# A change to a kernel

A Trainium2 kernel in raw Bass. Each change is traced through the code before it is run; then its result is given, and at the end why.

## The inputs

From the reference program:

~~~python
kernel_name = 'mk_recurrent_d1_jaxref_r4_74a9dc'
~~~

The reference program's inputs, by name, type and shape:

~~~text
L0_attn_x: float32 [8, 512, 256]
L0_attn_Wq: float32 [256, 256]
L0_attn_bq: float32 [256]
L0_attn_Wdown: float32 [256, 64]
L0_attn_bdown: float32 [64]
L0_attn_Wup: float32 [64, 512]
L0_attn_bup: float32 [512]
L0_attn_Wout: float32 [256, 256]
L0_attn_bout: float32 [256]
L0_ffn_W_qkv: float32 [256, 768]
L0_ffn_b_qkv: float32 [768]
L0_ffn_W_gate: float32 [256, 8]
L0_ffn_b_gate: float32 [8]
L0_ffn_W_experts: float32 [8, 256, 256]
L0_ffn_b_experts: float32 [8, 256]
~~~

## The kernel

This version passes the check below. Parts that the changes do not touch are left out, as marked.

~~~python
from contextlib import ExitStack
import concourse.bass as bass
from concourse import mybir
ALU = mybir.AluOpType
ACT = mybir.ActivationFunctionType
AX = mybir.AxisListType.X
F32 = mybir.dt.float32
F32R = mybir.dt.float32r
BF16 = mybir.dt.bfloat16
U32 = mybir.dt.uint32
P = 128
EPS = 1e-5
SLOTS = 16
GROUP = 4
PRODUCTS = 6
Q_PARTS = (0, 0, 1, 1, 0, 2)
K_PARTS = (0, 1, 0, 1, 2, 0)
STACK_DMAS = 2 * PRODUCTS
QK_SLOT = {6: 0, 7: 1, 13: 2, 14: 3}
def wait(engine, semaphore, count):
    if not isinstance(count, int) or count > 0:
        engine.wait_ge(semaphore, count)
def wait_apart(engine, passed, semaphore, count):
    wait(engine, semaphore, count)
    if not isinstance(count, int):
        engine.sem_inc(passed, 1)
def front_bank_users(s, prev, body, nxt):
    early = late = None
    if s % 4 == 0 and body:
        early = "bias"
    if s % 4 == 1 and (prev if s == 1 else body):
        early = "attn"
    if s % 4 == 2 and (nxt if s == 14 else body):
        early = "max"
    if nxt:
        if s == 15:
            early = "latent"
        late = {2: "xT", 3: "xT", 4: "xT", 5: "xT", 6: "qk", 7: "qk", 9: "v", 10: "v", 11: "v", 12: "v",
                13: "qk", 14: "qk", 15: "gateT"}.get(s)
    return early, late
def build(nc, x, Wq, bq, Wdown, bdown, Wup, bup, Wout, bout, W_qkv, b_qkv, W_gate, b_gate, W_experts, b_experts, out):
    B, T, D = x.shape
    E = W_gate.shape[1]
    L = Wdown.shape[1]
    H = 16
    DH = D // H
    TILES = T // P
    CH = D // P
    HC = H // CH
    assert (TILES, CH, H, E, 2 * L, GROUP) == (4, 2, 16, 8, P, 4) and B % 2 == 0
    ROWS = PRODUCTS * DH + 3
    SCALE = float(DH) ** -0.5
    HALF = H * H * DH // 2
    STACKED = 16 * STACK_DMAS
    QK, VG, DD, MQ, EX, WO = 0, 512, 776, 904, 1160, 3208
    NW = WO + D
    pieces = [(QK, 512), (VG, D + E), (DD, 2 * L), (MQ, D)] + [(EX + 512 * e, 512) for e in range(E // 2)] + [(WO, D)]
    PIECE = {start: n + 1 for n, (start, _) in enumerate(pieces)}
    with ExitStack() as ctx:
        def sb(name, shape, dt=F32):
            return ctx.enter_context(nc.sbuf_tensor(name, shape, dt))
        def bank(name, shape):
            return ctx.enter_context(nc.psum_tensor(name, shape, F32))
        def sem(name):
            return ctx.enter_context(nc.semaphore(name))
# ... lines 66 to 86 left out
        bout_all = sb("bout_all", [P, D])
        x_in = sb("x_in", [P, TILES, D])
        x_fin = sb("x_fin", [P, 2, D])
        stats = sb("stats", [P, TILES, 6])
        meanvar = sb("meanvar", [P, TILES, 2])
        vareps = sb("vareps", [P, TILES])
        rstd = sb("rstd", [P, TILES])
        xT_hi = sb("xT_hi", [P, 2, CH, T], F32R)
        xT_lo = sb("xT_lo", [P, 2, CH, T], F32R)
# ... lines 96 to 131 left out
        th = sb("th", [P, 2, D])
        p1 = [bank(f"p1_{i}", [P, T]) for i in range(2)]
        p2 = [bank(f"p2_{i}", [P, T]) for i in range(2)]
        p_av = bank("p_av", [P, T])
        p_moe = bank("p_moe", [P, 2, D])
        p_mla = bank("p_mla", [P, 2 * D])
        p_front = bank("p_front", [P, T])
        names = """st_done max_scores_done av_done moe_done mq_done mkv_done moT_done wo_done xT_done qk_done v_done latent_done
            gateT_done bias_done maxT_done attnT_done
            exp_done part1_done part2_done xhi_done lat_hi_done gexp_done cT_done z_begun mexp_done mohi_done m1_done
            av_out tanh_done scaled_done whi_done
            max_done stats_done meanvar_done xn_done xlo_done rest_done v_out logits_out gmax_done gshift_done gsum_done grec_done
            gate_done top_done topi_done topf_done pick_done picks_done combine_done chi_done clo_done cparts_done
            lat_lo_done mrest_done m2_done m3_done arec_done attn_out mq_out mkv_out scores_reduced values_reduced mmax_done mshift_done msum_done
            mrec_done mo_out molo_done s_out g_done w_done wlo_done eblo_done av_zeroed
            score_products value_products moe_one moe_added ve_done rstd_done part3_done z_ready res_done consts_done ident_zeroed iota_done half_done ones_done
            x_loaded bup_done dve_passed pool_passed sp_passed vones_done eb_ready bias_loaded""".split()
        S = {n: sem(n) for n in names}
        w_loaded = [sem(f"w_loaded{n}") for n in range(len(pieces) + 2)]
        stacked = [sem("stacked0"), sem("stacked1")]
        mrows = [sem("mrows0"), sem("mrows1")]
        xfin_loaded = [sem("xfin_loaded0"), sem("xfin_loaded1")]
        stored = [sem("stored0"), sem("stored1")]
        x_v = x.rearrange("b (t p) d -> b p t d", p=P)
        out_v = out.rearrange("b (t p) d -> b p t d", p=P)
        block = ctx.enter_context(nc.Block())
        def weight_views(w, start, width):
            if start != QK:
                return [(w[:, :, start:start + width], stage[:, :, start:start + width])]
            return [(w[:, c, QK:QK + width].rearrange("p (k d h) -> p k d h", d=DH, h=HC),
                     stage[:, c, QK:QK + width].rearrange("p (k h d) -> p k d h", d=DH, h=HC)) for c in range(CH)]
        def up_views(to, src):
            src = src.rearrange("p (h r d) -> p r h d", r=2, d=DH)
            return [(to[:, 0:D].rearrange("p (h d) -> p h d", h=H), src[:, 0]),
                    (to[:, D:2 * D].rearrange("p (d h) -> p h d", h=H), src[:, 1])]
        def batches(engine, slot):
            for s in range(1, SLOTS):
                slot(-1, s, 1, False, False, True)
            for s in range(SLOTS):
                slot(0, s, 0, False, True, True)
            with engine.Fori(0, (B - 2) // 2) as i:
                for par in (1, 0):
                    for s in range(SLOTS):
                        slot(2 * i + (1 if par else 2), s, par, True, True, True)
            for s in range(SLOTS):
                slot(B - 1, s, 1, True, True, False)
            for s in range(8):
                slot(B, s, 0, True, False, False)
        def max_unit(b, s, body, nxt):
            there = body if s <= 9 else nxt
            return there, 16 * b + s + 6, ((s + 6) // 4) % 4, (s + 2) % 4
        @block.sync
        def _(sp):
            def sp_wait(semaphore, count):
                wait_apart(sp, S["sp_passed"], semaphore, count)
            def load_weights():
                sp.dma_start(x_in[:], x_v[0]).then_inc(S["x_loaded"], 16)
                for n, (start, width) in enumerate(pieces):
                    to = stage[:, :, start:start + width]
                    if start == QK:
                        srcs = [(to, W_qkv[:, 0:512])]
                    elif start == VG:
                        srcs = [(to[:, :, 0:D], W_qkv[:, 2 * D:3 * D]), (to[:, :, D:D + E], W_gate)]
                    elif start == DD:
                        srcs = [(to[:, :, 0:L], Wdown), (to[:, :, L:2 * L], Wdown)]
                    elif start == MQ:
                        srcs = [(to, Wq)]
                    elif start == WO:
                        srcs = [(to, Wout)]
                    else:
                        e = (start - EX) // D
                        srcs = [(to[:, :, 0:D], W_experts[e]), (to[:, :, D:2 * D], W_experts[e + 1])]
                    for dst, src in srcs:
                        sp.dma_start(dst, src.rearrange("(c p) n -> p c n", p=P)).then_inc(w_loaded[n], 16)
                    if start == QK:
                        for i in range(4):
                            src = b_qkv[(i % 2) * D + (i // 2) * P:][0:P].rearrange("(h d) -> d h", h=HC)
                            sp.dma_start(bqk[:, i:i + 1], src, allow_slow_non_contiguous=True).then_inc(S["bias_loaded"], 16)
                        for r in range(2):
                            sp.dma_start(bdd[L * r:L * r + L, :], bdown.rearrange("(a n) -> n a", a=1), allow_slow_non_contiguous=True).then_inc(S["bias_loaded"], 16)
                        for dst, src in ((bvg_all[:, 0:D], b_qkv[2 * D:3 * D]), (bvg_all[:, D:D + E], b_gate), (bq_all[:], bq),
                                         (rest[:], bup), (bout_all[:], bout)):
                            n_src = src.shape[0]
                            sp.dma_start(dst, src.rearrange("(a n) -> a n", a=1).broadcast_to([P, n_src])).then_inc(S["bias_loaded"], 16)
                for r in range(2):
                    sp.dma_start(up_stage[L * r:L * r + L, :], Wup).then_inc(w_loaded[-2], 16)
                for r in range(4):
                    sp.dma_start(eb_stage[E * r:E * r + E, :], b_experts).then_inc(w_loaded[-1], 16)
            def stack(c, b):
                sp_wait(S["part3_done"], 4 * b + 2 * c + 2)
                sp_wait(S["st_done"], 64 * b - (32 if c == 0 else 0))
                heads = slice(HC * c, HC * c + HC)
                for r in range(PRODUCTS):
                    for to, which, part in ((q_stack, 0, Q_PARTS[r]), (k_stack, 1, K_PARTS[r])):
                        sp.dma_start(to[DH * r:DH * r + DH, heads, :], parts[:, which, part, :]).then_inc(stacked[c], 16)
            def slot(b, s, par, prev, body, nxt):
                if s == 0 and nxt:
                    sp_wait(S["xT_done"], 4 * (b + 1))
                    sp.dma_start(x_in[:], x_v[b + 1]).then_inc(S["x_loaded"], 16)
                if s == 0 and body:
                    stack(1, b)
                if s == 8 and nxt:
                    stack(0, b + 1)
                if prev and 3 <= s <= 6:
                    t = s - 3
                    sp_wait(stored[t % 2], 16 * (2 * (b - 1) + t // 2))
                    sp.dma_start(x_fin[:, t % 2, :], x_v[b - 1][:, t, :]).then_inc(xfin_loaded[t % 2], 16)
                if s % 4 == 2 and (nxt if s == 14 else body):
                    g = (s // 4 + 1) % 4
                    n = 4 * b + s // 4 + 1
                    sp_wait(S["m3_done"], n + 1)
                    for r in range(3):
                        row = PRODUCTS * DH + r
                        sp.dma_start(q_stack[row:row + 1, GROUP * g:GROUP * g + GROUP, :], mparts[:, g % 2, r, :]).then_inc(mrows[g % 2], 16)
                if prev and 4 <= s <= 7:
                    t = s - 4
                    sp_wait(S["res_done"], 4 * (b - 1) + t + 1)
                    sp.dma_start(out_v[b - 1][:, t, :], x_fin[:, t % 2, :]).then_inc(stored[t % 2], 16)
            load_weights()
            sp.wait_ge(S["eblo_done"], 1)
            sp.dma_start(eb[2 * E:4 * E, :].bitcast(F32), eb_low[2 * E:4 * E, :].bitcast(F32)).then_inc(S["eb_ready"], 16)
            batches(sp, slot)
            for p in range(2):
                sp.wait_ge(stored[p], 16 * 2 * B)
        @block.tensor
        def _(pe):
            def front_bank_free(b, s, late, prev, body, nxt):
                at, name = s, front_bank_users(s, prev, body, nxt)[0] if late else None
                while at > 0 and not name:
                    at -= 1
                    name = next((user for user in reversed(front_bank_users(at, prev, body, nxt)) if user), None)
                if not name:
                    if isinstance(b, int) and b == -1:
# ... lines 265 to 282 left out
            def split_matmul(to, xs, ws, done=None):
                n = 0
                for c in range(CH):
                    for i, j in ((0, 0), (0, 1), (1, 0)):
                        last = pe.matmul(to, xs(c)[i], ws(c)[j], start=(n == 0), stop=(n == 3 * CH - 1))
                        n += 1
                last.then_inc(S[done], 1)
            def weights(start, width):
                return lambda c: (w_hi[:, c, start:start + width], w_lo[:, c, start:start + width])
            def x_tile(par, t):
                return lambda c: (xT_hi[:, par, c, P * t:P * t + P], xT_lo[:, par, c, P * t:P * t + P])
            def x_row(par):
                return lambda c: (xT_hi[:, par, c, :], xT_lo[:, par, c, :])
            def scores_t(b, g, kt, s, i):
                n = 64 * b + 4 * s + i
                wait(pe, S["exp_done"], n - 1)
                h = GROUP * g + i
                pe.matmul(p2[i % 2][:, :], k_stack[:, h, P * kt:P * kt + P], q_stack[:, h, :],
                          start=True, stop=True).then_inc(S["st_done"], 1)
            def max_scores(u, g, i, qt):
                wait(pe, S["max_done"], 4 * u + qt - 1)
                h = GROUP * g + i
                pe.matmul(p1[qt % 2][:, :], q_stack[0:PRODUCTS * DH, h, P * qt:P * qt + P], k_stack[0:PRODUCTS * DH, h, :],
                          start=True, stop=True).then_inc(S["max_scores_done"], 1)
            def front(b, s, par, name):
                b1, par1 = b + 1, 1 - par
                if name == "attn":
                    wait(pe, S["av_out"], 4 * b + s // 4)
                    for qt in range(TILES):
                        last = pe.transpose(p_front[:, P * qt:P * qt + P], av[:, P * qt:P * qt + P], ident[:])
                    last.then_inc(S["attnT_done"], 1)
                if name == "bias":
                    if s == 0:
                        wait(pe, S["cT_done"], b + 1)
                    t = s // 4
                    pe.matmul(p_front[:, 0:D], cT[:, P * t:P * t + P], eb[:], start=True, stop=True).then_inc(S["bias_done"], 1)
                if name == "max":
                    g = (s // 4 + 1) % 4
                    wait(pe, S["max_done"], 16 * (4 * b + s // 4 + 2))
                    pe.transpose(p_front[0:16, 0:P], negmax[:, g % 2, :], ident[:]).then_inc(S["maxT_done"], 1)
                if name == "xT":
                    t = s - 2
                    wait(pe, S["xn_done"], 4 * b1 + t + 1)
                    for c in range(CH):
                        last = pe.transpose(p_front[:, P * c:P * c + P], x_in[:, t, P * c:P * c + P], ident[:])
                    last.then_inc(S["xT_done"], 1)
                if name == "qk":
                    i = QK_SLOT[s]
                    start = QK + (i % 2) * D + (i // 2) * P
                    if i == 0:
                        wait(pe, S["xlo_done"], 4 * b1 + 4)
                        wait(pe, S["xhi_done"], 4 * b1 + 4)
                    split_matmul(p_front[:, :], weights(start, P), x_row(par1), "qk_done")
                if name == "v":
                    split_matmul(p_front[:, 0:D + E], x_tile(par1, s - 9), weights(VG, D + E), "v_done")
                if name == "latent":
                    split_matmul(p_front[:, :], weights(DD, 2 * L), x_row(par1), "latent_done")
                if name == "gateT":
                    wait(pe, S["cparts_done"], 2 * (b1 + 1))
                    for t in range(TILES):
                        last = pe.transpose(p_front[0:4 * E, P * t:P * t + P],
                                            c_parts[:, t, :, :].rearrange("p r e -> p (r e)"), ident[:])
                    last.then_inc(S["gateT_done"], 1)
            def mla_early(b, t, j, body):
                tile = 4 * b + t
                if j == 1:
                    wait(pe, S["mo_out"], tile - 1)
                    wait(pe, S["mkv_out"], tile + 1 if body else TILES * B)
                    for c in range(CH):
                        last = pe.transpose(p_mla[:, P * c:P * c + P], mo[:, P * c:P * c + P], ident[:])
                    last.then_inc(S["moT_done"], 1)
                if j == 2:
                    wait(pe, S["molo_done"], tile - 1)
                    wait(pe, S["mohi_done"], tile - 1)
                    split_matmul(p_mla[:, 0:D], lambda c: (moT_hi[:, c, :], moT_lo[:, c, :]), weights(WO, D), "wo_done")
            def values(b, s, par):
                t, j = ((s - 1) // 4) % 4, (s - 1) % 4
                wait(pe, S["exp_done"], 4 * (16 * b + s))
                if s == 1:
                    wait(pe, S["v_out"], 4 * b + 4)
                if j == 0:
                    wait(pe, S["av_out"], 4 * b + t)
                for i in range(GROUP):
                    last = pe.matmul(p_av[32 * i:32 * i + DH + 1, :], v_one[:, par, j, GROUP * t + i, :],
                                     probs[:, (s - 1) % 2, i, :], start=(j == 0), stop=(j == 3))
                last.then_inc(S["av_done"], 1)
            def slot(b, s, par, prev, body, nxt):
                t, j = s // 4, s % 4
                n = 16 * b + s
                tile = 4 * b + t
                there, u, mg, mi = max_unit(b, s, body, nxt)
                early, late = front_bank_users(s, prev, body, nxt)
                if there and mi == 0 and mg in (0, 2):
                    wait(pe, stacked[mg // 2], STACKED * (b + 1 + (1 if mg == 0 else 0)))
                if body:
                    if j == 0:
                        wait(pe, mrows[t % 2], 48 * (2 * b + t // 2 + 1))
                    if s == 0 and isinstance(b, int) and b == 0:
                        pe.wait_ge(S["wlo_done"], len(pieces) + 1)
                    scores_t(b, t, j, s, 0)
                    scores_t(b, t, j, s, 1)
                if j in (1, 2) and (prev if t <= 1 else body):
                    mla_early(b, t, j, body)
                if there:
                    max_scores(u, mg, mi, 0)
                    max_scores(u, mg, mi, 1)
                if prev if s == 0 else body:
                    values(b, s, 1 - par if s == 0 else par)
                if early:
                    front_bank_free(b, s, False, prev, body, nxt)
                    front(b, s, par, early)
                if body:
                    scores_t(b, t, j, s, 2)
                    scores_t(b, t, j, s, 3)
                if j == 0 and body:
                    wait(pe, S["mq_out"], tile + 1)
                    if s == 0:
                        wait(pe, S["lat_lo_done"], b + 1)
                    pe.matmul(p_mla[:, :], latent[:, P * t:P * t + P], up_hi[:], start=True, stop=False)
                    pe.matmul(p_mla[:, :], latent[:, P * t:P * t + P], up_lo[:], start=False, stop=True).then_inc(S["mkv_done"], 1)
                if there:
                    max_scores(u, mg, mi, 2)
                    max_scores(u, mg, mi, 3)
                if body:
                    wait(pe, S["scaled_done"], 2 * n)
                    split_matmul(p_moe[:].rearrange("p e f -> p (e f)"), x_tile(par, t), weights(EX + 512 * j, 512), "moe_done")
                if late:
                    front_bank_free(b, s, True, prev, body, nxt)
                    front(b, s, par, late)
                if j == 3 and (nxt if t == 3 else body):
                    wait(pe, S["s_out"], tile - 1)
                    split_matmul(p_mla[:, 0:D], x_tile(1 - par, 0) if t == 3 else x_tile(par, t + 1), weights(MQ, D), "mq_done")
            pe.wait_ge(S["consts_done"], 1)
            pe.wait_ge(S["wlo_done"], len(pieces) + 1)
            pe.wait_ge(S["eb_ready"], 16)
            pe.wait_ge(S["ones_done"], 1)
            pe.wait_ge(S["av_zeroed"], 1)
            pe.wait_ge(S["vones_done"], 2)
            batches(pe, slot)
        @block.scalar
        def _(act):
            def exponentials(b, s, par, i):
                n = 64 * b + 4 * s + i
                wait(act, S["st_done"], n + 1)
                if i == 0:
                    wait(act, S["av_done"], 16 * b + s - 1)
                act.activation(probs[:, s % 2, i, :], p2[i % 2][:, :], ACT.Exp, scale=SCALE).then_inc(S["exp_done"], 1)
            def front(b, s, par, name):
                b1, par1 = b + 1, 1 - par
                if name == "bias":
                    t = s // 4
                    wait(act, S["bias_done"], 4 * b + t + 1)
                    if s == 0:
                        wait(act, S["g_done"], 4 * (b - 1))
                    act.activation(z[:, par, t, :], p_front[:, 0:D], ACT.Copy).then_inc(S["z_begun"], 1)
                if name == "max":
                    g = (s // 4 + 1) % 4
                    n = 4 * b + s // 4 + 1
                    wait(act, S["maxT_done"], n + 1)
                    wait(act, mrows[g % 2], 48 * (2 * b + (s // 4 + 1) // 2))
                    act.activation(mparts[:, g % 2, 0, :], p_front[0:16, 0:P], ACT.Copy).then_inc(S["m1_done"], 1)
                if name == "xT":
                    t = s - 2
                    wait(act, S["xT_done"], 4 * b1 + t + 1)
                    if t == 0:
                        wait(act, S["moe_done"], 16 * b)
                        wait(act, S["mq_done"], 4 * b)
                    act.activation(xT_hi[:, par1, :, P * t:P * t + P], p_front[:, 0:D].rearrange("p (c n) -> p c n", c=CH),
                                   ACT.Copy).then_inc(S["xhi_done"], 1)
                if name == "qk":
                    i = QK_SLOT[s]
                    n = 4 * b1 + i
                    wait(act, S["qk_done"], n + 1)
                    if i >= 2:
                        wait(act, stacked[0], STACKED * (b1 + 1))
                    else:
                        wait(act, stacked[1], STACKED * b1)
                    act.activation(parts[:, i % 2, 0, :], p_front[:, :], ACT.Identity, bias=bqk[:, i:i + 1]).then_inc(S["part1_done"], 1)
                if name == "latent":
                    wait(act, S["latent_done"], b1 + 1)
                    wait(act, S["mkv_done"], 4 * b1)
                    act.activation(latent[:], p_front[:, :], ACT.Identity, bias=bdd[:, 0:1]).then_inc(S["lat_hi_done"], 1)
                if name == "gateT":
                    wait(act, S["gateT_done"], b1 + 1)
                    act.activation(cT[:], p_front[0:4 * E, :], ACT.Copy).then_inc(S["cT_done"], 1)
            def slot(b, s, par, prev, body, nxt):
                t, j = s // 4, s % 4
                n = 16 * b + s
                tile = 4 * b + t
                early, late = front_bank_users(s, prev, body, nxt)
                if body:
                    exponentials(b, s, par, 0)
                    exponentials(b, s, par, 1)
                if nxt and s - 1 in QK_SLOT:
                    i = QK_SLOT[s - 1]
                    wait(act, S["rest_done"], 4 * (b + 1) + i + 1)
                    act.activation(parts[:, i % 2, 1, :], rest[:], ACT.Copy).then_inc(S["part2_done"], 1)
                if j == 1 and (prev if t <= 1 else body):
                    wait(act, S["moT_done"], tile - 1)
                    wait(act, S["wo_done"], tile - 2)
                    act.activation(moT_hi[:], p_mla[:, 0:D].rearrange("p (c n) -> p c n", c=CH), ACT.Copy).then_inc(S["mohi_done"], 1)
                if j == 0 and (prev if t == 0 else body):
                    wait(act, S["av_done"], n)
                    wait(act, S["attnT_done"], 4 * b + t - 1)
                    act.activation(av[:], p_av[:, :], ACT.Copy).then_inc(S["av_out"], 1)
                if early:
                    front(b, s, par, early)
                if body:
                    exponentials(b, s, par, 2)
                    exponentials(b, s, par, 3)
                    wait(act, S["moe_done"], n + 1)
                    for k in range(2):
                        e = 2 * j + k
                        wait(act, S["moe_added" if k else "moe_one"], n)
                        act.activation(scaled[:, k, :], p_moe[:, k, :], ACT.Copy,
                                       scale=combine[:, par, t, e:e + 1]).then_inc(S["scaled_done"], 1)
                if j == 3 and body:
                    wait(act, S["mshift_done"], tile + 1)
                    act.activation(msc[:, t % 2], msc[:, t % 2], ACT.Exp, scale=SCALE).then_inc(S["mexp_done"], 1)
                if s == 13 and nxt:
                    wait(act, S["gshift_done"], b + 2)
                    act.activation(gate[:], gshift[:], ACT.Exp).then_inc(S["gexp_done"], 1)
                if prev and 4 <= s <= 7:
                    f = s - 4
                    wait(act, S["z_ready"], b)
                    wait(act, S["res_done"], 4 * (b - 1) + max(f - 1, 0))
                    act.activation(th[:, f % 2, :], z[:, 1 - par, f, :], ACT.Tanh, scale=0.5).then_inc(S["tanh_done"], 1)
                if late:
                    front(b, s, par, late)
            for n, (start, width) in enumerate(pieces):
                two = start in (VG, DD) or EX <= start < WO
                act.wait_ge(w_loaded[n], 32 if two else 16)
                for to, src in weight_views(w_hi, start, width):
                    last = act.activation(to, src, ACT.Copy)
                last.then_inc(S["whi_done"], 1)
            act.wait_ge(w_loaded[-2], 32)
            for to, src in up_views(up_hi[:], up_stage):
                last = act.activation(to, src, ACT.Copy)
            last.then_inc(S["whi_done"], 1)
            act.wait_ge(w_loaded[-1], 64)
            act.activation(eb[:], eb_stage, ACT.Copy).then_inc(S["whi_done"], 1)
            act.wait_ge(S["bias_loaded"], 16 * 11)
            for to, src in up_views(bup_all[:], rest[:]):
                last = act.activation(to, src, ACT.Copy)
            last.then_inc(S["bup_done"], 1)
            batches(act, slot)
        @block.vector
        def _(dve):
            def row_max(u, mg, mi, qt):
                wait(dve, S["max_scores_done"], 4 * u + qt + 1)
                if mi == 0 and qt == 0:
                    wait(dve, S["maxT_done"], front_group(u) - 1)
                dve.tensor_reduce(negmax[:, mg % 2, 4 * mi + qt:4 * mi + qt + 1], p1[qt % 2][:, :], AX, ALU.max,
                                  negate=True).then_inc(S["max_done"], 1)
            def front_group(u):
                return u // 4 if isinstance(u, int) else u_group[0]
            u_group = [0]
            def sum_scores(tile, m, lo):
                wait(dve, S["score_products"], 2 * tile + lo + 1)
                if lo == 0:
                    wait(dve, S["value_products"], 2 * tile - 2)
                dve.tensor_reduce(msc[:, m, 8 * lo:8 * lo + 8, :].rearrange("p h g -> p (h g)"),
                                  prod[:, 1 - lo, :].rearrange("p (a d) -> p a d", d=DH), AX, ALU.add).then_inc(S["scores_reduced"], 1)
            def sum_values(tile, lo):
                wait(dve, S["value_products"], 2 * tile + lo + 1)
                if lo == 0:
                    wait(dve, S["moT_done"], tile)
                dve.tensor_reduce(mo[:, P * lo:P * lo + P], prod[:, lo, :].rearrange("p (a g) -> p a g", g=H),
                                  AX, ALU.add).then_inc(S["values_reduced"], 1)
            def front(b, s, par, name):
                b1, par1 = b + 1, 1 - par
                if name == "attn":
                    n = 4 * b + s // 4
                    g = (s // 4 - 1) % 4
                    wait(dve, S["attnT_done"], n)
                    o4 = p_front[:, :].rearrange("p (q h r) -> p q h r", q=TILES, h=GROUP)
                    wait(dve, S["attn_out"], n - 1)
                    dve.reciprocal(arec[:], o4[:, :, :, DH]).then_inc(S["arec_done"], 1)
                    wait(dve, S["arec_done"], n)
                    if s == 5:
                        wait(dve, S["z_ready"], b)
                    dve.tensor_tensor(attn[:, :, GROUP * DH * g:GROUP * DH * (g + 1)].rearrange("p q (h d) -> p q h d", h=GROUP),
                                      o4[:, :, :, 0:DH], arec[:].unsqueeze(3).broadcast_to([P, TILES, GROUP, DH]),
                                      ALU.mult).then_inc(S["attn_out"], 1)
                if name == "max":
                    g = (s // 4 + 1) % 4
                    n = 4 * b + s // 4 + 1
                    wait(dve, S["m1_done"], n + 1)
                    wait(dve, S["m3_done"], n)
                    dve.tensor_tensor(mrest[:], p_front[0:16, 0:P], mparts[:, g % 2, 0, :], ALU.subtract).then_inc(S["mrest_done"], 1)
                    wait(dve, S["mrest_done"], n + 1)
                    dve.tensor_copy(mparts[:, g % 2, 1, :], mrest[:]).then_inc(S["m2_done"], 1)
                    wait(dve, S["m2_done"], n + 1)
                    dve.tensor_tensor(mparts[:, g % 2, 2, :], mrest[:], mparts[:, g % 2, 1, :], ALU.subtract).then_inc(S["m3_done"], 1)
                if name == "xT":
                    t = s - 2
                    wait(dve, S["xhi_done"], 4 * b1 + t + 1)
                    at = (slice(None), par1, slice(None), slice(P * t, P * t + P))
                    dve.tensor_tensor(xT_lo[at], p_front[:, 0:D].rearrange("p (c n) -> p c n", c=CH), xT_hi[at].bitcast(F32),
                                      ALU.subtract).then_inc(S["xlo_done"], 1)
                if name == "qk":
                    i = QK_SLOT[s]
                    n = 4 * b1 + i
                    wait(dve, S["part1_done"], n + 1)
                    wait(dve, S["part3_done"], n)
                    dve.scalar_tensor_tensor(out=rest[:], in0=p_front[:, :], scalar=bqk[:, i:i + 1], in1=parts[:, i % 2, 0, :],
                                             op0=ALU.add, op1=ALU.subtract).then_inc(S["rest_done"], 1)
                if name == "v":
                    t = s - 9
                    wait(dve, S["v_done"], 4 * b1 + t + 1)
                    if t == 0:
                        wait(dve, S["av_done"], 16 * b)
                        wait(dve, S["gshift_done"], b1)
                    dve.tensor_tensor(v_one[:, par1, t, :, 0:DH], p_front[:, 0:D].rearrange("p (h d) -> p h d", h=H),
                                      bvg_all[:, 0:D].rearrange("p (h d) -> p h d", h=H), ALU.add).then_inc(S["v_out"], 1)
                    dve.tensor_tensor(logits[:, t, :], p_front[:, D:D + E], bvg_all[:, D:D + E], ALU.add).then_inc(S["logits_out"], 1)
                if name == "latent":
                    wait(dve, S["lat_hi_done"], b1 + 1)
                    dve.scalar_tensor_tensor(out=latent[L:P, :], in0=p_front[L:P, :], scalar=bdd[L:P, 0:1],
                                             in1=latent[L:P, :].bitcast(F32), op0=ALU.add, op1=ALU.subtract).then_inc(S["lat_lo_done"], 1)
            def gate_softmax(b1):
                wait(dve, S["logits_out"], 4 * b1 + 4)
                dve.tensor_reduce(gsum[:], logits[:], AX, ALU.max).then_inc(S["gmax_done"], 1)
                wait(dve, S["gmax_done"], b1 + 1)
                wait(dve, S["combine_done"], b1)
                dve.tensor_tensor(gshift[:], logits[:], gsum[:].unsqueeze(2).broadcast_to([P, TILES, E]), ALU.subtract).then_inc(S["gshift_done"], 1)
            def gate_top(b, b1, par1):
                wait(dve, S["gexp_done"], b1 + 1)
                dve.tensor_reduce(gsum[:], gate[:], AX, ALU.add).then_inc(S["gsum_done"], 1)
                wait(dve, S["gsum_done"], b1 + 1)
                dve.reciprocal(gsum[:], gsum[:]).then_inc(S["grec_done"], 1)
                wait(dve, S["grec_done"], b1 + 1)
                dve.tensor_tensor(gate[:], gate[:], gsum[:].unsqueeze(2).broadcast_to([P, TILES, E]), ALU.mult).then_inc(S["gate_done"], 1)
                wait_apart(dve, S["dve_passed"], S["gate_done"], b1 + 1)
                for t in range(TILES):
                    dve.max(top[:, t, :], gate[:, t, :]).then_inc(S["top_done"], 1)
                for t in range(TILES):
                    wait_apart(dve, S["dve_passed"], S["top_done"], 4 * b1 + t + 1)
                    dve.max_index(topi[:, t, :], top[:, t, :], gate[:, t, :]).then_inc(S["topi_done"], 1)
                wait(dve, S["topi_done"], 4 * b1 + 4)
                dve.tensor_copy(topf[:], topi[:, :, 0:2]).then_inc(S["topf_done"], 1)
                wait(dve, S["topf_done"], b1 + 1)
                for k in range(2):
                    dve.tensor_tensor(pick[:, k, :, :], iota[:], topf[:, :, k:k + 1].broadcast_to([P, TILES, E]), ALU.is_equal).then_inc(S["pick_done"], 1)
                wait(dve, S["pick_done"], 2 * (b1 + 1))
                dve.tensor_tensor(pick[:, 0, :, :], pick[:, 0, :, :], pick[:, 1, :, :], ALU.add).then_inc(S["picks_done"], 1)
                wait(dve, S["picks_done"], b1 + 1)
                wait(dve, S["scaled_done"], 32 * b)
                dve.tensor_tensor(combine[:, par1, :, :], gate[:], pick[:, 0, :, :], ALU.mult).then_inc(S["combine_done"], 1)
                wait(dve, S["combine_done"], b1 + 1)
                wait(dve, S["gateT_done"], b1)
                dve.tensor_copy(c_hi[:], combine[:, par1, :, :]).then_inc(S["chi_done"], 1)
                wait(dve, S["chi_done"], b1 + 1)
                both = [P, TILES, 2, E]
                dve.tensor_copy(c_parts[:, :, 0::2, :], c_hi[:].bitcast(F32).unsqueeze(2).broadcast_to(both)).then_inc(S["cparts_done"], 1)
                dve.tensor_tensor(c_parts[:, :, 1::2, :], combine[:, par1, :, :].unsqueeze(2).broadcast_to(both),
                                  c_hi[:].bitcast(F32).unsqueeze(2).broadcast_to(both), ALU.subtract).then_inc(S["cparts_done"], 1)
            def slot(b, s, par, prev, body, nxt):
                t, j = s // 4, s % 4
                tile = 4 * b + t
                two_before = prev if t <= 1 else body
                b1, par1 = b + 1, 1 - par
                there, u, mg, mi = max_unit(b, s, body, nxt)
                u_group[0] = 4 * b + (s + 6) // 4
                early, _ = front_bank_users(s, prev, body, nxt)
                if there:
                    row_max(u, mg, mi, 0)
                    row_max(u, mg, mi, 1)
                if s > 0:
                    _, written = front_bank_users(s - 1, prev, body, nxt)
                    if written:
                        front(b, s - 1, par, written)
                if nxt and 2 <= s <= 5:
                    k = s - 2
                    if k == 0:
                        wait(dve, S["rstd_done"], b1 + 1)
                    dve.tensor_scalar(x_in[:, k, :], x_in[:, k, :], meanvar[:, k, 0:1], rstd[:, k:k + 1],
                                      ALU.subtract, ALU.mult).then_inc(S["xn_done"], 1)
                if j == 0 and body:
                    wait(dve, S["mq_done"], tile + 1)
                    wait(dve, S["score_products"], 2 * tile)
                    dve.tensor_tensor(mq[:], p_mla[:, 0:D], bq_all[:], ALU.add).then_inc(S["mq_out"], 1)
                if j == 0 and (prev if t == 0 else body):
                    wait(dve, S["mexp_done"], tile)
                    dve.tensor_reduce(msum[:], msc[:, (t - 1) % 2], AX, ALU.add).then_inc(S["msum_done"], 1)
                if j == 0 and two_before:
                    sum_values(tile - 2, 1)
                if j == 0 and (prev if t == 0 else body):
                    wait(dve, S["msum_done"], tile)
                    wait(dve, S["mo_out"], tile - 2)
                    dve.reciprocal(mrec[:, (t - 1) % 2, :], msum[:]).then_inc(S["mrec_done"], 1)
                if j == 0 and two_before:
                    wait(dve, S["values_reduced"], 2 * tile - 2)
                    wait(dve, S["mrec_done"], tile - 1)
                    dve.tensor_tensor(mo[:].rearrange("p (h d) -> p h d", h=H), mo[:].rearrange("p (h d) -> p h d", h=H),
                                      mrec[:, t % 2, :].unsqueeze(2).broadcast_to([P, H, DH]), ALU.mult).then_inc(S["mo_out"], 1)
                if j == 1 and two_before:
                    wait(dve, S["mohi_done"], tile - 1)
                    wait(dve, S["wo_done"], tile - 2)
                    dve.tensor_tensor(moT_lo[:], p_mla[:, 0:D].rearrange("p (c n) -> p c n", c=CH), moT_hi[:].bitcast(F32),
                                      ALU.subtract).then_inc(S["molo_done"], 1)
                if j == 1 and (prev if t == 0 else body):
                    sum_values(tile - 1, 0)
                if j == 2 and body:
                    sum_scores(tile, t % 2, 0)
                if j == 3 and body:
                    sum_scores(tile, t % 2, 1)
                    wait(dve, S["scores_reduced"], 2 * tile + 2)
                    dve.tensor_reduce(mmax[:], msc[:, t % 2], AX, ALU.max).then_inc(S["mmax_done"], 1)
                    wait(dve, S["mmax_done"], tile + 1)
                    dve.tensor_tensor(msc[:, t % 2], msc[:, t % 2], mmax[:].unsqueeze(2).broadcast_to([P, H, H]), ALU.subtract).then_inc(S["mshift_done"], 1)
                if there:
                    row_max(u, mg, mi, 2)
                    row_max(u, mg, mi, 3)
                if early:
                    front(b, s, par, early)
                if nxt and s == 1:
                    wait(dve, S["x_loaded"], 16 * (b1 + 1))
                    for k in range(TILES):
                        dve.bn_stats(stats[:, k, :], x_in[:, k, :]).then_inc(S["stats_done"], 1)
                    wait(dve, S["stats_done"], 4 * (b1 + 1))
                    wait_apart(dve, S["dve_passed"], S["xn_done"], 4 * b1)
                    wait_apart(dve, S["dve_passed"], S["ve_done"], b1)
                    for k in range(TILES):
                        dve.bn_aggr(meanvar[:, k, :], stats[:, k, :]).then_inc(S["meanvar_done"], 1)
                if j == 0 and body:
                    wait(dve, S["mkv_done"], tile + 1)
                    wait(dve, S["value_products"], 2 * tile - 2)
                    dve.tensor_tensor(mkv[:, t % 2].rearrange("p r n -> p (r n)"), p_mla[:, :], bup_all[:], ALU.add).then_inc(S["mkv_out"], 1)
                if j == 2 and two_before:
                    wait(dve, S["wo_done"], tile - 1)
                    if t >= 2:
                        wait(dve, S["w_done"], tile - 5)
                    else:
                        wait(dve, S["w_done"], 4 * (b - 1))
                    dve.tensor_tensor(s_mla[:, (t - 2) % 4, :], p_mla[:, 0:D], bout_all[:], ALU.add).then_inc(S["s_out"], 1)
                if s == 13 and nxt:
                    gate_softmax(b1)
                if s == 14 and nxt:
                    gate_top(b, b1, par1)
                if prev and 4 <= s <= 7:
                    f = s - 4
                    n = 4 * (b - 1) + f
                    wait(dve, S["tanh_done"], n + 1)
                    dve.scalar_tensor_tensor(out=th[:, f % 2, :], in0=th[:, f % 2, :], scalar=1.0, in1=z[:, 1 - par, f, :],
                                             op0=ALU.add, op1=ALU.mult).then_inc(S["g_done"], 1)
                    wait(dve, S["g_done"], n + 1)
                    wait(dve, S["s_out"], n + 1)
                    dve.scalar_tensor_tensor(out=th[:, f % 2, :], in0=th[:, f % 2, :], scalar=0.5, in1=s_mla[:, f, :],
                                             op0=ALU.mult, op1=ALU.mult).then_inc(S["w_done"], 1)
            dve.memset(p_av[:, :], 0.0).then_inc(S["av_zeroed"], 1)
            for n, (start, width) in enumerate(pieces):
                dve.wait_ge(S["whi_done"], n + 1)
                for (to, src), (high, _) in zip(weight_views(w_lo, start, width), weight_views(w_hi, start, width)):
                    last = dve.tensor_tensor(to, src, high.bitcast(F32), ALU.subtract)
                last.then_inc(S["wlo_done"], 1)
            dve.wait_ge(S["whi_done"], len(pieces) + 1)
            for (to, src), (high, _) in zip(up_views(up_lo[:], up_stage), up_views(up_hi[:], up_stage)):
                last = dve.tensor_tensor(to, src, high.bitcast(F32), ALU.subtract)
            last.then_inc(S["wlo_done"], 1)
            dve.wait_ge(S["whi_done"], len(pieces) + 2)
            dve.tensor_tensor(eb_low, eb_stage, eb[:].bitcast(F32), ALU.subtract).then_inc(S["eblo_done"], 1)
            dve.wait_ge(S["bias_loaded"], 16 * 11)
            dve.wait_ge(S["bup_done"], 1)
# ... lines 747 to 749 left out
        def _(pool):
            def score_product(tile, m, lo):
                heads = slice(8 * lo, 8 * lo + 8)
                shape = [P, 8, H, H]
                if lo == 0:
                    wait(pool, S["mkv_out"], tile + 1)
                wait(pool, S["values_reduced"], 2 * tile - 2 + lo)
                pool.tensor_tensor(prod[:, 1 - lo, :].rearrange("p (h g d) -> p h g d", h=8, g=H),
                                   mq[:].rearrange("p (h d) -> p h d", h=H)[:, heads, :].unsqueeze(2).broadcast_to(shape),
                                   mkv[:, m, 0, :].rearrange("p (g d) -> p g d", g=H).unsqueeze(1).broadcast_to(shape),
                                   ALU.mult).then_inc(S["score_products"], 1)
            def value_product(tile, m, lo, body):
                heads = slice(8 * lo, 8 * lo + 8)
# ... lines 763 to 769 left out
                pool.tensor_tensor(prod[:, lo, :].rearrange("p (h d g) -> p h d g", h=8, d=H),
                                   msc[:, m, heads, :].unsqueeze(2).broadcast_to(shape),
                                   mkv[:, m, 1, :].rearrange("p (d g) -> p d g", d=DH).unsqueeze(1).broadcast_to(shape),
                                   ALU.mult).then_inc(S["value_products"], 1)
            def add_experts(n, tile, z_tile, first):
                if first:
                    wait(pool, S["z_begun"], tile + 1)
                wait(pool, S["scaled_done"], 2 * n + 2)
                wait(pool, S["moe_added"], n)
                pool.tensor_tensor(z_tile, z_tile, scaled[:, 0, :], ALU.add).then_inc(S["moe_one"], 1)
                wait(pool, S["moe_one"], n + 1)
                pool.tensor_tensor(z_tile, z_tile, scaled[:, 1, :], ALU.add).then_inc(S["moe_added"], 1)
            def slot(b, s, par, prev, body, nxt):
                t, j = s // 4, s % 4
                tile = 4 * b + t
                n = 16 * b + s
                before = prev if t == 0 else body
                b1 = b + 1
                if prev if s == 0 else body:
                    add_experts(n - 1, tile - (1 if j == 0 else 0), z[:, 1 - par, 3, :] if s == 0 else z[:, par, (s - 1) // 4, :], j == 1)
                if nxt and s == 1:
                    wait(pool, S["meanvar_done"], 4 * (b1 + 1))
                    wait_apart(pool, S["pool_passed"], S["rstd_done"], b1)
                    pool.tensor_scalar(vareps[:], meanvar[:, :, 1], EPS, None, ALU.add).then_inc(S["ve_done"], 1)
                    wait(pool, S["ve_done"], b1 + 1)
                    wait(pool, S["xn_done"], 4 * b1)
                    pool.tensor_tensor(rstd[:], vareps[:], half[:], ALU.pow).then_inc(S["rstd_done"], 1)
                if nxt and s - 1 in QK_SLOT:
                    i = QK_SLOT[s - 1]
                    wait(pool, S["part2_done"], 4 * b1 + i + 1)
                    pool.tensor_tensor(parts[:, i % 2, 2, :], rest[:], parts[:, i % 2, 1, :], ALU.subtract).then_inc(S["part3_done"], 1)
                if j == 0 and before:
                    value_product(tile - 1, (t - 1) % 2, 0, body)
                if j in (1, 2) and body:
                    score_product(tile, t % 2, j - 1)
                if j == 3 and before:
                    value_product(tile - 1, (t - 1) % 2, 1, body)
                if prev and s == 2:
                    wait(pool, S["attn_out"], 4 * b)
                    wait(pool, S["moe_added"], 16 * b)
                    pool.tensor_tensor(z[:, 1 - par], z[:, 1 - par], attn[:], ALU.add).then_inc(S["z_ready"], 1)
                if prev and 4 <= s <= 7:
                    f = s - 4
                    wait(pool, S["w_done"], 4 * (b - 1) + f + 1)
                    wait(pool, xfin_loaded[f % 2], 16 * (2 * (b - 1) + f // 2 + 1))
                    pool.tensor_tensor(x_fin[:, f % 2, :], th[:, f % 2, :], x_fin[:, f % 2, :], ALU.add).then_inc(S["res_done"], 1)
# ... lines 816 to 829 left out
_INS = ["L0_attn_x", "L0_attn_Wq", "L0_attn_bq", "L0_attn_Wdown", "L0_attn_bdown", "L0_attn_Wup", "L0_attn_bup", "L0_attn_Wout",
        "L0_attn_bout", "L0_ffn_W_qkv", "L0_ffn_b_qkv", "L0_ffn_W_gate", "L0_ffn_b_gate", "L0_ffn_W_experts", "L0_ffn_b_experts"]
def kernel(**inputs):
# ... lines 833 to 838 left out
    for name in _INS:
        a = np.ascontiguousarray(inputs[name])
        arrays[f"in_{name}"] = a
        args.append(nc.dram_tensor(f"in_{name}", a.shape, m.dt.from_np(a.dtype), kind="ExternalInput").ap())
    out = nc.dram_tensor("out", inputs["L0_attn_x"].shape, m.dt.float32, kind="ExternalOutput").ap()
# ... lines 844 to 846 left out
~~~

## The check

Each version is built for the chip and then run in the instruction-level simulator with its race detector on. The run must end, and the outputs must be finite and agree with the reference within bounds. A version can fail by a data race, a semaphore race, a deadlock, NaN or inf, wrong values, a read of memory that it has not written, or a refusal by the build. The simulator fills memory that was never written with NaN and refuses most reads of bytes that still belong to an earlier tile. The race detector takes semaphore waits and drains, with what follows from them, as order. Queue order serves between TensorE's matmuls and transposes, except in the row-tile case below; on another engine it does not order a compute instruction's write after an earlier compute instruction's read, whatever the distance. It also counts as data races, when nothing orders them, two engines on one PSUM bank and 32-partition quadrant, reads included; two matmuls from different row tiles of one tiling mode into one bank and quadrant; and two Pool instructions in which different Q7 cores both read or both write the same 16 partitions, the cores being counted from each operand's start partition. A wait on an engine's compute instruction covers its earlier compute instructions. Most reads of SBUF or PSUM bytes last written under another tensor's name are refused, padding included.

## Change 1, to the kernel above

~~~diff
--- before.py
+++ after.py
@@ -165,7 +165,7 @@
             return [(to[:, 0:D].rearrange("p (h d) -> p h d", h=H), src[:, 0]),
                     (to[:, D:2 * D].rearrange("p (d h) -> p h d", h=H), src[:, 1])]
         def batches(engine, slot):
-            for s in range(1, SLOTS):
+            for s in range(SLOTS):
                 slot(-1, s, 1, False, False, True)
             for s in range(SLOTS):
                 slot(0, s, 0, False, True, True)
@@ -381,11 +381,11 @@
                         pe.wait_ge(S["wlo_done"], len(pieces) + 1)
                     scores_t(b, t, j, s, 0)
                     scores_t(b, t, j, s, 1)
-                if j in (1, 2) and (prev if t <= 1 else body):
-                    mla_early(b, t, j, body)
                 if there:
                     max_scores(u, mg, mi, 0)
                     max_scores(u, mg, mi, 1)
+                if j in (1, 2) and (prev if t <= 1 else body):
+                    mla_early(b, t, j, body)
                 if prev if s == 0 else body:
                     values(b, s, 1 - par if s == 0 else par)
                 if early:
@@ -496,6 +496,8 @@
                         wait(act, S["moe_added" if k else "moe_one"], n)
                         act.activation(scaled[:, k, :], p_moe[:, k, :], ACT.Copy,
                                        scale=combine[:, par, t, e:e + 1]).then_inc(S["scaled_done"], 1)
+                if late:
+                    front(b, s, par, late)
                 if j == 3 and body:
                     wait(act, S["mshift_done"], tile + 1)
                     act.activation(msc[:, t % 2], msc[:, t % 2], ACT.Exp, scale=SCALE).then_inc(S["mexp_done"], 1)
@@ -507,8 +509,6 @@
                     wait(act, S["z_ready"], b)
                     wait(act, S["res_done"], 4 * (b - 1) + max(f - 1, 0))
                     act.activation(th[:, f % 2, :], z[:, 1 - par, f, :], ACT.Tanh, scale=0.5).then_inc(S["tanh_done"], 1)
-                if late:
-                    front(b, s, par, late)
             for n, (start, width) in enumerate(pieces):
                 two = start in (VG, DD) or EX <= start < WO
                 act.wait_ge(w_loaded[n], 32 if two else 16)
@@ -644,20 +644,12 @@
                 b1, par1 = b + 1, 1 - par
                 there, u, mg, mi = max_unit(b, s, body, nxt)
                 u_group[0] = 4 * b + (s + 6) // 4
-                early, _ = front_bank_users(s, prev, body, nxt)
+                early, late = front_bank_users(s, prev, body, nxt)
                 if there:
                     row_max(u, mg, mi, 0)
                     row_max(u, mg, mi, 1)
-                if s > 0:
-                    _, written = front_bank_users(s - 1, prev, body, nxt)
-                    if written:
-                        front(b, s - 1, par, written)
-                if nxt and 2 <= s <= 5:
-                    k = s - 2
-                    if k == 0:
-                        wait(dve, S["rstd_done"], b1 + 1)
-                    dve.tensor_scalar(x_in[:, k, :], x_in[:, k, :], meanvar[:, k, 0:1], rstd[:, k:k + 1],
-                                      ALU.subtract, ALU.mult).then_inc(S["xn_done"], 1)
+                if early:
+                    front(b, s, par, early)
                 if j == 0 and body:
                     wait(dve, S["mq_done"], tile + 1)
                     wait(dve, S["score_products"], 2 * tile)
@@ -694,9 +686,15 @@
                 if there:
                     row_max(u, mg, mi, 2)
                     row_max(u, mg, mi, 3)
-                if early:
-                    front(b, s, par, early)
-                if nxt and s == 1:
+                if late:
+                    front(b, s, par, late)
+                if nxt and 1 <= s <= 4:
+                    k = s - 1
+                    if k == 0:
+                        wait(dve, S["rstd_done"], b1 + 1)
+                    dve.tensor_scalar(x_in[:, k, :], x_in[:, k, :], meanvar[:, k, 0:1], rstd[:, k:k + 1],
+                                      ALU.subtract, ALU.mult).then_inc(S["xn_done"], 1)
+                if nxt and s == 0:
                     wait(dve, S["x_loaded"], 16 * (b1 + 1))
                     for k in range(TILES):
                         dve.bn_stats(stats[:, k, :], x_in[:, k, :]).then_inc(S["stats_done"], 1)
~~~

### Trace

1. Hunks in order.
   - `batches`: the prologue loop becomes `range(SLOTS)`, so all five engines also run `slot(-1, 0, 1, False, False, True)`.
   - PE: `mla_early` moves behind `max_scores` 0 and 1. It touches `p_mla`, p1, `moT_done` and `wo_done`.
   - ACT, two hunks: the `late` front moves ahead of the `msc` Exp, the gate Exp and the Tanh. It touches `p_front`, `xT_hi`, `parts` and `cT`.
   - DVE, first hunk: `late` is now kept. The `s - 1` front and the `x_in` normalisation leave the top, and the early front moves there.
   - DVE, second hunk: the late front runs in its own slot, normalisation moves to slots 1 to 4 with `k = s - 1`, and `bn_stats`/`bn_aggr` move to slot 0.

2. New prologue slot, by engine.
   - PE: `body` and `prev` are False, `there` is `body` for s = 0, and `late` has no entry for 0. It issues nothing.
   - ACT: s - 1 = -1 is not in `QK_SLOT`, so it issues nothing.
   - Pool: `before` is False and the rstd block needs s == 1, so the visible slot issues nothing.
   - DVE: `if nxt and s == 0:` is now true, so it runs the statistics. Without the extra slot the first batch would get none.
   - SP: `if s == 0 and nxt:` is true as well. That branch was not entered for b = -1 before.

3. Does SP's new trip do something already done? `load_weights` still begins with `sp.dma_start(x_in[:], x_v[0]).then_inc(S["x_loaded"], 16)`. In slot(-1, 0) SP runs `sp_wait(S["xT_done"], 4 * (b + 1))` with count 0, and `wait` issues no instruction for an integer 0. `wait_apart` adds none either. Then comes `sp.dma_start(x_in[:], x_v[b + 1])`, which is x_v[0] again. So x_in is loaded twice for batch 0, and `x_loaded` goes to 32 where batch 0 accounts for 16.

4. What orders the second load against the first? SP's only wait between them is `sp.wait_ge(S["eblo_done"], 1)`. That increment comes from DVE after `whi_done` waits, and ACT's increments come after `w_loaded` waits. No printed instruction on that chain waits on `x_loaded`. The Trainium skill's DMA page states that DMAs on one queue may finish writing out of order, and that the ordering to rely on is the completion semaphore of the earlier DMA. That semaphore is not waited on here. The same page says strongly ordered increments cover earlier writes of an engine, so the `w_loaded` chain may help on silicon. The decision is better taken on the reader.

5. What orders the second load against the statistics? DVE in slot(-1, 0) has `wait(dve, S["x_loaded"], 16 * (b1 + 1))` with b1 = 0, so count 16. The first load alone supplies 16. `bn_stats(stats[:, k, :], x_in[:, k, :])` then reads all four tiles. SP's second load needs only `eblo_done`, which DVE raised before entering `batches`. SP has also to issue the small `eb` DMA, without waiting for it. DVE still has the bias waits and the partly left-out lines 747 to 749, but nothing there could make DVE's count of 16 mean 32. The write of x_in and the read of x_in therefore have no order in either direction: a data race.

6. Does it spread? Slot 1 normalises x_in in place, `dve.tensor_scalar(x_in[:, k, :], x_in[:, k, :], ...)`, gated by `rstd_done`, which descends from that same statistics pass. The duplicate DMA may overwrite a normalised tile, giving a write against a write. PE's xT transposes of x_in read after `xn_done`, equally unordered with the DMA. In slot(0, 0), `bn_stats` waits for 32, which the two batch 0 loads already give, so it need not wait for x_v[1]. Every later batch is one load short in the same way.

7. Is it also a semaphore race? The wait for 16 can be met by a mixture of both DMAs' increments, and the second DMA's increment is unordered with that wait. The DMA page warns of exactly this with two DMAs sharing one semaphore. It is a second fault from the same line. The DMA's data lands before its completion increment, so the memory conflict is met first if accesses are checked as they happen.

8. PE hunk: can the swap deadlock? At j = 1 `max_scores` 0 and 1 wait on `max_done` up to 4u, from the preceding unit's `row_max`. DVE runs `row_max` 0 and 1 before anything that needs `mohi_done`. `mla_early` j = 1 waits for `mo_out`, raised in DVE's j = 0 slot, and `mkv_out` for `tile + 1`, also raised there. At j = 2 it waits on `molo_done` from DVE's j = 1. No cycle.

9. ACT hunk: the late front now precedes Tanh. At s = 4, xT needs `xT_done`, and PE reaches it after the moe matmul. PE's wait is `scaled_done` for 2n, from the previous slot. ACT's own scaled writes wait on `moe_one` n (k = 0) and `moe_added` n (k = 1), both raised by Pool's first work in the slot. For qk at s = 13, the gate Exp comes after it; DVE's qk front runs before `gate_softmax`, so `gshift_done` still follows. Closed.

10. DVE early front: at s = 2, "max" needs `m1_done`, from PE's transpose after `max_done` reaches 64b + 32. Units up to 16b + 7 give 4 * (16b + 8) = 64b + 32, all in earlier slots. At s = 5 "attn" waits `z_ready` b, which Pool raises at s = 2. Closed.

11. DVE late front: at s = 4 it now precedes the `mkv` addition. It waits `xhi_done`, and the PE and ACT work before that needs `mq_out`, raised earlier in DVE's slot, not this tile's `mkv_out`. For qk, i = 1 at s = 7 needs `part3_done` 4b1 + 1, raised by Pool in slot 7 from the `rest` written at s = 6. The body of `front_bank_free` is partly left out and stays unjudged. Normalisation k = 0 in slot 1 feeds PE's xT at s = 2, and k = 3 in slot 4 feeds t = 3 at s = 5. Closed as far as printed.

12. Weighing: the reorderings hold as far as the printed lines go. The lengthened prologue makes SP load x_in again while DVE is released by the first load's 16. That is certain from the printed lines on every schedule. The forecast is a data race on x_in between the duplicate DMA and an earlier DMA write or DVE's `bn_stats`, with a semaphore race on `x_loaded` as the next likeliest report.

Verdict before the run: it fails with a data race (chance of passing: 3 in 100).

### Result

The version failed with a data race.

~~~text
RaceCondition: Single-core race (core 0)
WRITE(x_in) without proper synchronization with prior op READ(x_in) which is DVE instruction #15, but this WRITE is only synchronized with DVE instructions through #14. The current op is SDMA packets on HWDGE queue of SP (qSPDynamicHW) engines 0,1,2,3,4,5,6,7,8,9,10,11,12,13,14,15 (#34 on engine 0).
Prior Instruction I-5768 : DVE BNStats wait:S[x_loaded]>=16 out=[dt.float32@stats_set:[[24, 128], [1, 6]]] in=[dt.float32@x_in_set:[[1024, 128], [1, 256]]]  update:S[stats_done]++1
Current Instruction I-87 :  SP DMACopy out=[dt.float32@x_in_set:[[1024, 128], [256, 4], [1, 256]]] in=[dt.float32@in_L0_attn_x_set:[[256, 128], [32768, 4], [1, 256]]] queue=qSPDynamicHW mode=Copy oob_is_err=True cce_op=AluOpType.bypass single_packet=False ant_dge_precooked=True  update:S[x_loaded]+=16
~~~

## Trying a fix

Steps 3 and 5 found it: I-87 is SP's second batch-0 load of `x_in`, #34 on engine 0; I-5768, DVE #15, is a `bn_stats` read released by `x_loaded` 16. SP's order reaches only #14. Guarding `slot` preserves the early load and the longer prologue.

~~~diff
--- before.py
+++ after.py
@@ -226,5 +226,5 @@
                         sp.dma_start(to[DH * r:DH * r + DH, heads, :], parts[:, which, part, :]).then_inc(stacked[c], 16)
             def slot(b, s, par, prev, body, nxt):
-                if s == 0 and nxt:
+                if s == 0 and body and nxt:
                     sp_wait(S["xT_done"], 4 * (b + 1))
                     sp.dma_start(x_in[:], x_v[b + 1]).then_inc(S["x_loaded"], 16)
~~~

`body` is False in slot(-1, 0), so only `load_weights` loads batch 0 and `x_loaded` reaches 16. In slot(0, 0), SP waits for `xT_done` 4 before loading batch 1; DVE then waits for 32, and later counts match. The reordered fronts could hide another race or a deadlock, and `front_bank_free` is partly left out. The printed waits close without a cycle, so passing is likely. Chance of passing: 89 in 100.

The patched version passed the check.

The run confirms that one guard removes the race and that no further fault shows under the check; the patched version was not run on a chip. The patch cures the fault: the duplicate load is gone and no wait is added. It gives up no printed part of the change and keeps the early load in `load_weights`. The reordered fronts passed together, so no hunk is proven alone.

## Why change 1 failed

The rule that decides the case is the check's: a write needs order after an earlier read of the same bytes by another engine, and that order comes from semaphore waits or drains and what follows from them. SP's preceding wait on `eblo_done` counts an increment that DVE makes before that read, so it cannot supply the order.

The SP lines were the same in the passing kernel, where a prologue that started at slot 1 never entered that branch for batch -1.

A chip could be harmed too (not run). By the code, the late copy can overwrite tiles normalised in place, and the surplus 16 lets `slot(0, 0)` pass its wait for 32 before `x_v[1]` is loaded.

The trace in hindsight. The forecast of a data race was right, and step 5 decided it. The counts recompute: 32 increments where batch 0 accounts for 16, 64b + 32 in step 10, and `part3_done` 4b1 + 1 in step 11.

The result settles which pair is reported: DVE's read against SP's DMA write, not the write against a write that step 12 also allowed. Step 7 went too far in calling the increments on `x_loaded` a second fault. An increment that a wait did not count is safe also when it is ordered after the increments that the wait counted. Step 7 did not test that, although the strongly ordered increments of step 4 may give that order on silicon and so rule out its mixture there. The report names no semaphore race, so that part of the forecast stays unproven. Its pass also bears out the reorderings of steps 8 to 11, taken together, for this check. Step 11 left `front_bank_free` unjudged, and step 5 set aside left-out lines.

To carry over. When a prologue loop shared by several engines gains a slot, evaluate every engine's guards for that slot, and check that each load it newly issues is ordered after the earlier accesses of its bytes and is allowed for in the counts that the waits use; a repeat of a load from the set-up code may be neither.
